# A change to a kernel

A Trainium2 kernel in raw Bass. Each change is traced through the code before it is run; then its result is given, and at the end why.

## The inputs

The reference program's inputs, by name, type and shape:

~~~text
x: float32 [8, 56, 128]
ctx_1024: float32 [8, 1500, 128]
g_xattn: float32 [1]
g_ffn: float32 [1]
L0_xattn_w_q: float32 [128, 1024]
L0_xattn_w_k: float32 [128, 1024]
L0_xattn_w_v: float32 [128, 1024]
L0_xattn_w_o: float32 [1024, 128]
L0_ffn_router_w: float32 [128, 14]
L0_ffn_rms_w: float32 [14, 128]
L0_ffn_w1: float32 [14, 128, 256]
L0_ffn_w2: float32 [14, 256, 128]
L0_ffn_rms_w_s: float32 [2, 128]
L0_ffn_w1_s: float32 [2, 128, 256]
L0_ffn_w2_s: float32 [2, 256, 128]
~~~

## The kernel

This version passes the check below. Parts that the changes do not touch are left out, as marked.

~~~python
from contextlib import ExitStack
import concourse.bass as bass
from concourse import mybir
FP32 = mybir.dt.float32
FP32R = mybir.dt.float32r
BF16 = mybir.dt.bfloat16
INT32 = mybir.dt.int32
ACT = mybir.ActivationFunctionType
ALU = mybir.AluOpType
AX = mybir.AxisListType
B, Q, D = 8, 56, 128
KEYS = 1500
HEADS, HEAD = 16, 64
INNER = HEADS * HEAD
ROUTED, SHARED, HIDDEN = 14, 2, 256
EXPERTS = ROUTED + SHARED
TOKENS = B * Q
P = 128
PAIRS = B // 2
ROWS = 2 * Q
SLOT = 64
BANK = 512
KC = 12
KP = KEYS // KC
CHUNKS = INNER // P
GROUPS = HEADS // 4
SCALE = HEAD ** -0.5
MASKED = -10000.0
LN_EPS = 1e-5
RMS_EPS = 1.1920929e-07
GATE_EPS = 1e-9
SCORE_LIMIT = 4900.0
CTX_COLS = KEYS * D // P
GUARD_LIMIT = SCORE_LIMIT ** 2 / (2 * SCALE ** 2 * D * P)
def head_of(group, i):
    return 8 * (group // 2) + 2 * i + group % 2
RING_JOBS = (
    [f"A{g}" for g in range(GROUPS)]
    + [f"K{s}" for s in range(8)] + ["xnT"] + [f"K{s}" for s in range(8, HEADS)]
    + [f"M{g}" for g in range(GROUPS)]
)
for _t in range(PAIRS):
    RING_JOBS += [f"P{_t}.{half}" for half in range(2)]
    RING_JOBS += [f"C{_t}.{bb}.{odd}" for bb in range(2) for odd in range(2)]
RING_BANKS = 4
WARM_PRODUCTS = 38
SPLIT_PRODUCTS = 10
LOOP_FROM = 4
UNROLL = 6
LOOP_STEPS = (EXPERTS - LOOP_FROM) // UNROLL
G_HEAD_STEPS = 4
G_BATCH_STEPS = 1 + HEADS * G_HEAD_STEPS
SPLIT_JOBS = [j for j in RING_JOBS if j[0] in "AP"]
ACT_JOBS = [j for j in RING_JOBS if j in SPLIT_JOBS or j[0] == "C"
            or (j != "xnT" and int(j.lstrip("KM")) % 2 == 0)]
DVE_JOBS = [j for j in RING_JOBS if j in SPLIT_JOBS or j not in ACT_JOBS]
STACK = SLOT + Q
def build(nc, A, out):
    ctx = ExitStack()
    with ctx:
        def sb(name, shape, dt=FP32):
            return ctx.enter_context(nc.sbuf_tensor(name, shape, dt))
        def pb(name, shape, dt=FP32):
            return ctx.enter_context(nc.psum_tensor(name, shape, dt))
        def sem(name):
            return ctx.enter_context(nc.semaphore(name))
        wkq_space = sb("wkq_space", [P, 2 * INNER])
        wkq = wkq_space[:, :].rearrange("p (n w c d) -> p n w c d", n=2, w=2, c=CHUNKS // 2)
        wvo = sb("wvo", [P, 2, CHUNKS, D])
        wvT, wo = wvo[:, 0, :, :], wvo[:, 1, :, :]
        A_hi = sb("A_hi", [P, HEADS, D], FP32R)
        A_lo = sb("A_lo", [P, HEADS, D], FP32R)
        M = wkq_space[:, :].rearrange("p (h d) -> p h d", h=HEADS)
# ... lines 74 to 76 left out
        xnT = sb("xnT", [P, B, SLOT])
# ... lines 78 to 91 left out
        hidden = [hidden_slots[:, s, :, :] for s in range(2)]
        square_junk = sb("square_junk", [P, CTX_COLS], BF16)
        ident = sb("ident", [P, P])
        mask_full = sb("mask_full", [P, Q])
        mask = sb("mask", [P, Q], FP32R)
        ident_r = sb("ident_r", [P, P], FP32R)
        causal_all = sb("causal_all", [Q, KC, 5])
        row_max = sb("row_max", [P, HEADS])
        row_sum = sb("row_sum", [P, HEADS])
# ... lines 101 to 111 left out
        guard_parts = sb("guard_parts", [P, GROUPS + B])
        guard_max = sb("guard_max", [P, 2])
        guard_pair = sb("guard_pair", [1, 2])
        guard_prod = sb("guard_prod", [1, 1])
        guard_ok = sb("guard_ok", [1, 1], INT32)
# ... lines 117 to 127 left out
        half = sb("half", [ROWS, PAIRS])
# ... lines 129 to 152 left out
        moe = h_rows
        def lay(space, at, rows, n):
            return space[0:rows, at:at + n]
        key_space = keyproj[:, :, :].rearrange("p h n -> p (h n)")
# ... lines 157 to 171 left out
        g_attn_dram = nc.dram_tensor("g_attn_dram", [TOKENS, D], FP32, kind="Internal").ap()
        ring = pb("ring", [P, RING_BANKS, BANK])
        score_ps = pb("score_ps", [P, 2, BANK])
        attn_ps = pb("attn_ps", [P, BANK])
        misc_ps = pb("misc_ps", [P, BANK])
        first_tiles = (PAIRS - 1) * ROWS
        h_parts = [(range(PAIRS - 1), slice(0, first_tiles), misc_ps),
                   ([PAIRS - 1], slice(first_tiles, TOKENS), attn_ps)]
        def logit_col(t):
            return first_tiles + t * ROUTED
# ... lines 182 to 202 left out
        S = {n: sem(n) for n in names}
        wkq_loaded = [sem(f"wkq_loaded{n}") for n in range(2)]
        ctx_loaded = [sem(f"ctx_loaded{n}") for n in range(B // 2)]
        def bank_of(job):
            return RING_JOBS.index(job) % RING_BANKS
        def evacuated(job):
            if job in DVE_JOBS:
                return S["dve_drained"], DVE_JOBS.index(job) + 1
            return S["act_drained"], ACT_JOBS.index(job) + 1
        def wait_bank_free(pe, job):
            n = RING_JOBS.index(job)
            if n >= RING_BANKS:
                pe.wait_ge(*evacuated(RING_JOBS[n - RING_BANKS]))
        def wait_filled(eng, job):
            eng.wait_ge(S["ring_filled"], RING_JOBS.index(job) + 1)
        def bank(job, cols=BANK, rows=P):
            return ring[0:rows, bank_of(job), 0:cols]
# ... lines 220 to 239 left out
        def _(sp):
            def context(n):
                batches = slice(2 * n, 2 * n + 2)
                sp.dma_start(ctx_all[:, batches, :],
                             A["ctx_1024"][batches, :, :].rearrange("b k d -> b (k d)")
                             .rearrange("b (p c) -> p b c", p=P)).then_inc(ctx_loaded[n], 16)
            for n in range(2):
                sp.dma_start(wkq[:, n, :, :, :], A["wkq"][:, n, :, :, :]).then_inc(wkq_loaded[n], 16)
            sp.dma_start(ctx_headT[:, :], A["ctx_headT"]).then_inc(S["ctx_headT_loaded"], 16)
            sp.dma_start(x_rows[:, :, :], A["x_rows"]).then_inc(S["x_loaded"], 16)
            sp.dma_start(columns[:, :], A["columns"]).then_inc(S["columns_loaded"], 16)
            sp.dma_start(ctx_head[:, :, :], A["ctx_head"]).then_inc(S["ctx_head_loaded"], 16)
            sp.dma_start(w1[:, 0:SHARED, :], A["w1_shared"]).then_inc(S["w1_shared_loaded"], 16)
            sp.dma_start(wvo[:, :, :, :], A["wvo"]).then_inc(S["wvo_loaded"], 16)
            for n in range(B // 2):
                context(n)
            sp.dma_start(w1[:, SHARED:EXPERTS, :], A["w1"]).then_inc(S["w1_loaded"], 16)
            sp.dma_start(w2[:, 0:SHARED, :, :], A["w2_shared"]).then_inc(S["w2_shared_loaded"], 16)
            sp.dma_start(w2[:, SHARED:EXPERTS, :, :], A["w2"]).then_inc(S["w2_loaded"], 16)
            out_rows = out.rearrange("b q d -> (b q) d").rearrange("(t p) d -> p t d", p=ROWS)
            for t in range(PAIRS):
                sp.wait_ge(S["result_ready"], t + 1)
                sp.dma_start(out_rows[:, t, :], moe[:, t, :]).then_inc(S["stored"], 16)
            sp.wait_ge(S["stored"], 16 * PAIRS)
        @block.gpsimd
        def _(pool):
            nc.gpsimd.memset(ident[:, :], 0.0).then_inc(S["ident_zero"], 1)
            nc.gpsimd.memset(minus_half[:, :], -0.5)
            pool.wait_ge(S["ident_zero"], 1)
            nc.gpsimd.affine_select(out=ident[:, :], in_=ident[:, :], compare_op=ALU.not_equal,
                                    fill=1.0, base=0, pattern=[[-1, P]], channel_multiplier=1)\
                .then_inc(S["ident_ready"], 1)
            nc.gpsimd.memset(mask_full[:, :], 0.0)
            nc.gpsimd.memset(causal_all[:, :, :], 0.0).then_inc(S["causal_zero"], 1)
            nc.gpsimd.memset(xnT[:, :, :], 0.0).then_inc(S["slots_zero"], 1)
            nc.gpsimd.memset(probs[:, :, :, :], 0.0).then_inc(S["probs_zero"], 1)
            pool.wait_ge(S["causal_zero"], 1)
            for s in range(2):
                rows = mask_full[s * SLOT:(s + 1) * SLOT, :]
                nc.gpsimd.affine_select(out=rows, in_=rows, compare_op=ALU.is_ge, fill=MASKED / SCALE,
                                        base=0, pattern=[[-1, Q]], channel_multiplier=1)\
                    .then_inc(S["causal_slots"], 1)
                pool.wait_ge(S["causal_slots"], s + 1)
            nc.gpsimd.affine_select(out=causal_all[:, :, :], in_=causal_all[:, :, :],
                                    compare_op=ALU.is_ge, fill=MASKED, base=0,
                                    pattern=[[-1, KC], [-KC, 5]], channel_multiplier=1)
            nc.gpsimd.tensor_copy(mask[:, :], mask_full[:, :])
            pool.wait_ge(S["ident_ready"], 1)
            nc.gpsimd.tensor_copy(ident_r[:, :], ident[:, :]).then_inc(S["causal_ready"], 1)
            nc.gpsimd.iota(rank[:, :, :], pattern=[[0, PAIRS], [-1, ROUTED]], base=ROUTED,
                           channel_multiplier=0, allow_small_or_imprecise_dtypes=True)
            nc.gpsimd.memset(half[:, :], 0.5).then_inc(S["moe_consts_ready"], 1)
            pool.wait_ge(S["moe_consts_ready"], 1)
            pool.wait_ge(S["ln1_var_ready"], 1)
            nc.gpsimd.tensor_tensor(ln_rstd[:, :], ln_var[:, :], minus_half[:, :], ALU.pow)\
                .then_inc(S["ln1_rstd_ready"], 1)
            def scale_w1(slot, e, weights, factors):
# ... lines 297 to 299 left out
                nc.gpsimd.tensor_tensor(w1_hi[slot][:, :], weights, scale, ALU.mult)\
                    .then_inc(S["w1_hi_ready"], 1)
                pool.wait_ge(S["w1_hi_ready"], e + 1)
                pool.wait_ge(S["w1_full_ready"], e + 1)
                nc.gpsimd.tensor_tensor(w1_lo[slot][:, :], w1_full[:, :],
                                        w1_hi[slot][:, :].bitcast(FP32), ALU.subtract)\
                    .then_inc(S["w1_scaled_ready"], 1)
            def scale_w1_static(e):
                if e:
                    pool.wait_ge(S["w1_scaled_ready"], e)
                scale_w1(e % 2, e, w1[:, e, :], rms_cols[:, e:e + 1])
            pool.wait_ge(S["xn_ready"], 1)
            pool.wait_ge(S["ctx_head_loaded"], 16)
            nc.gpsimd.tensor_copy(ctx_hi[:, :, :], ctx_head[:, :, :])\
                .then_inc(S["ctx_hi_ready"], 1)
# ... lines 315 to 328 left out
            nc.gpsimd.tensor_tensor(h_scale[:, 0:PAIRS - 1], h_base[:, 0:PAIRS - 1],
                                    minus_half[:, 0:PAIRS - 1], ALU.pow)\
                .then_inc(S["g_h_scale_ready"], 1)
            pool.wait_ge(S["ratio_square_ready"], 1)
            nc.gpsimd.tensor_tensor(ratio[:, :], ratio_square[:, :], half[:, :], ALU.pow)\
                .then_inc(S["ratio_ready"], 1)
            pool.wait_ge(S["w1_loaded"], 16)
            pool.wait_ge(S["hidden_filled"], 1)
            scale_w1_static(2)
            pool.wait_ge(S["hidden_filled"], 2)
            scale_w1_static(3)
            with pool.Fori(0, LOOP_STEPS) as i:
                for u in range(UNROLL):
                    e = i * UNROLL + (LOOP_FROM + u)
                    pool.wait_ge(S["hidden_filled"], e - 1)
                    pool.wait_ge(S["w1_scaled_ready"], e)
                    scale_w1((LOOP_FROM + u) % 2, e,
                             w1[:, bass.ds(e, 1), :].rearrange("p a f -> p (a f)"),
                             rms_cols[:, bass.ds(e, 1)])
        @block.tensor
        def _(pe):
            pe.wait_ge(S["warm_ready"], 1)
            def keep_warm(products, dst):
                for _n in range(products):
                    nc.tensor.matmul(dst, warm[:, :], warm[:, :], start=True, stop=True)
            keep_warm(WARM_PRODUCTS, misc_ps[:, 0:P])
            pe.wait_ge(S["ident_ready"], 1)
            for g in range(GROUPS):
                n = g // 2
                if g % 2 == 0:
                    pe.wait_ge(wkq_loaded[n], 16)
                wait_bank_free(pe, f"A{g}")
                r = HEAD * (g % 2)
                for i in range(4):
                    c = head_of(g, i) // 2 - 4 * n
                    last = nc.tensor.matmul(ring[:, bank_of(f"A{g}"), i * D:(i + 1) * D],
                                            wkq[r:r + HEAD, n, 0, c, :], wkq[r:r + HEAD, n, 1, c, :],
                                            start=True, stop=True)
                last.then_inc(S["ring_filled"], 1)
            def project_keys(s):
                job = f"K{s}"
                if s % 4 == 0:
                    pe.wait_ge(*evacuated(f"A{s // 4}"))
                if s == 0:
                    pe.wait_ge(S["ctx_headT_hi_ready"], 1)
                    pe.wait_ge(S["ctx_headT_lo_ready"], 1)
                wait_bank_free(pe, job)
                sums = ring[:, bank_of(job), 0:B * Q]
                nc.tensor.matmul(sums, A_hi[:, s, :], ctx_headT_hi[:, :], start=True, stop=False)
                nc.tensor.matmul(sums, A_hi[:, s, :], ctx_headT_lo[:, :], start=False, stop=False)
                nc.tensor.matmul(sums, A_lo[:, s, :], ctx_headT_hi[:, :], start=False, stop=True)\
                    .then_inc(S["ring_filled"], 1)
            for s in range(8):
                project_keys(s)
            pe.wait_ge(S["xn_ready"], 1)
            wait_bank_free(pe, "xnT")
            for t in range(PAIRS):
                last = nc.tensor.transpose(ring[:, bank_of("xnT"), t * ROWS:(t + 1) * ROWS],
                                           xn_rows[:, t, :], ident[0:ROWS, 0:ROWS])
            last.then_inc(S["ring_filled"], 1)
            def scores(t, half):
                if t:
                    pe.wait_ge(S["shifted_ready"], 2 * (t - 1) + half + 1)
                nc.tensor.matmul(score_ps[:, half, 0:8 * Q], ident_r[:, :],
                                 mask[:, :].unsqueeze(1).to_broadcast([P, 8, Q]),
                                 start=True, stop=False)
                for bb in range(2):
                    b = 2 * t + bb
                    last = nc.tensor.matmul(
                        score_ps[bb * SLOT:(bb + 1) * SLOT, half, 0:8 * Q],
                        xnT[:, b, :], keyproj[:, 8 * half:8 * half + 8, b * Q:(b + 1) * Q],
                        start=False, stop=True)
                last.then_inc(S["scores_ready"], 1)
            for s in range(8, 11):
                project_keys(s)
            pe.wait_ge(*evacuated("xnT"))
            pe.wait_ge(S["causal_ready"], 1)
            for s in (6, 7):
                pe.wait_ge(*evacuated(f"K{s}"))
            scores(0, 0)
            for s in range(11, HEADS):
                project_keys(s)
            def transpose_probs(t):
                for half in range(2):
                    pe.wait_ge(S["probs_ready"], 2 * t + half + 1)
                    job = f"P{t}.{half}"
                    wait_bank_free(pe, job)
                    for i in range(4):
                        h = 8 * half + 2 * i
                        last = nc.tensor.transpose(
                            ring[:, bank_of(job), i * P:(i + 1) * P],
                            probs[:, t % 2, h:h + 2, :].rearrange("p h s -> p (h s)"), ident[:, :])
                    last.then_inc(S["ring_filled"], 1)
            def mix_context(t, bb):
                cols = slice(bb * Q, (bb + 1) * Q)
                for n, (weights, moving) in enumerate(((ctx_hi, probs_hi), (ctx_lo, probs_hi),
                                                       (ctx_hi, probs_lo))):
                    for half in range(2):
                        if bb == 0 and n == 0:
                            pe.wait_ge(S["act_drained"], ACT_JOBS.index(f"P{t}.{half}") + 1)
                        if bb == 0 and n == 2:
                            pe.wait_ge(S["dve_drained"], DVE_JOBS.index(f"P{t}.{half}") + 1)
                    for odd in range(2):
                        job = f"C{t}.{bb}.{odd}"
                        if n == 0:
                            wait_bank_free(pe, job)
                        rows = slice(odd * SLOT, odd * SLOT + Q)
                        last = nc.tensor.matmul(ring[:, bank_of(job), 0:8 * Q],
                                                weights[rows, 2 * t + bb, :], moving[rows, :, cols],
                                                start=(n == 0), stop=(n == 2))
                        if n == 2:
                            last.then_inc(S["ring_filled"], 1)
            def attention_out(t):
                if t == 0:
                    pe.wait_ge(*evacuated("M3"))
                    pe.wait_ge(*evacuated("M2"))
                else:
                    pe.wait_ge(S["x1_ready"], t)
                for odd in range(2):
                    for bb in range(2):
                        pe.wait_ge(*evacuated(f"C{t}.{bb}.{odd}"))
                    for c in range(HEADS // 2):
                        s = 2 * c + odd
                        last = nc.tensor.matmul(attn_ps[0:ROWS, 0:D], mixT[:, s, :], M[:, s, :],
                                                start=(s == 0), stop=(s == HEADS - 1))
                last.then_inc(S["attn_done"], 1)
            def transpose_rows(part, filled):
                tiles, cols, sums = h_parts[part]
                for t in tiles:
                    last = nc.tensor.transpose(sums[:, t * ROWS:(t + 1) * ROWS], h_rows[:, t, :],
                                               ident[0:ROWS, 0:ROWS])
                last.then_inc(filled, 1)
            pe.wait_ge(S["wvo_loaded"], 16)
            for g in range(GROUPS):
                if g == 2:
                    for s in (14, 15):
                        pe.wait_ge(*evacuated(f"K{s}"))
                    scores(0, 1)
                wait_bank_free(pe, f"M{g}")
                r = HEAD * (g % 2)
                for i in range(4):
                    c = head_of(g, i) // 2
                    last = nc.tensor.matmul(ring[:, bank_of(f"M{g}"), i * D:(i + 1) * D],
                                            wvT[r:r + HEAD, c, :], wo[r:r + HEAD, c, :],
                                            start=True, stop=True)
                last.then_inc(S["ring_filled"], 1)
            for t in range(PAIRS):
                transpose_probs(t)
                if t == PAIRS - 1:
                    pe.wait_ge(S["guard_max_ready"], 1)
                    for k in range(2):
                        last = nc.tensor.transpose(misc_ps[0:1, k * P:(k + 1) * P],
                                                   guard_max[:, k:k + 1], ident[:, :])
                    last.then_inc(S["guard_rows_ready"], 1)
                    pe.wait_ge(S["shifted_ready"], 2 * PAIRS)
                    keep_warm(SPLIT_PRODUCTS, score_ps[:, 0, 0:P])
                if t == 0:
                    pe.wait_ge(S["ctx_lo_ready"], 1)
                if t + 1 < PAIRS:
                    scores(t + 1, 0)
                for bb in range(2):
                    mix_context(t, bb)
                if t + 1 < PAIRS:
                    scores(t + 1, 1)
                if t == PAIRS - 1:
                    pe.wait_ge(S["guard_ready"], 1)
                    ok = pe.value_load(guard_ok[0:1, 0:1], min_val=0, max_val=1)
                    pe.wait_ge(S["h_ready"], PAIRS - 1)
                    transpose_rows(0, S["hT_filled"])
                attention_out(t)
            with pe.If(ok < 1):
                with pe.Fori(0, B) as b:
                    pe.wait_ge(S["g_batch_ready"], b + 1)
                    pe.wait_ge(S["g_ctx_loaded"], (b + 1) * 16)
# ... lines 503 to 556 left out
            def output_tile(dst, slot, t, w2_chunk):
                for c in range(2):
                    last = nc.tensor.matmul(dst, hidden[slot][:, c, t * ROWS:(t + 1) * ROWS],
                                            w2_chunk(c), start=(c == 0), stop=(c == 1))
                return last
            def expert_output(place, slot, w2_chunk):
                for t in range(PAIRS):
                    last = output_tile(out_banks[place][0:ROWS, t * D:(t + 1) * D], slot, t, w2_chunk)
                last.then_inc(S["expert_done"], 1)
            def static_w2(e):
                return lambda c: w2[:, e, c, :]
# ... lines 568 to 608 left out
        def _(act):
            act.wait_ge(S["warm_ready"], 1)
            nc.scalar.activation(table_probe[:, :], warm[0:1, 0:1], ACT.Exp)\
                .then_inc(S["table_loaded"], 1)
            def evacuate_own(jobs):
                for job in jobs:
                    if job in ACT_JOBS:
                        dst, src = evacuation(job)
                        wait_filled(act, job)
                        nc.scalar.activation(dst[0], src, ACT.Copy).then_inc(S["act_drained"], 1)
            def square_sum(n, column, src):
                if n:
                    act.wait_ge(S["squares_done"], n)
                rows, cols = src.shape[0], src.shape[1]
                nc.scalar.activation(square_junk[0:rows, 0:cols], src, ACT.Square,
                                     accum_out=guard_parts[0:rows, column:column + 1])\
                    .then_inc(S["squares_done"], 1)
            def context_squares(batches):
                for b in batches:
                    act.wait_ge(ctx_loaded[b // 2], 16)
                    square_sum(GROUPS + b, GROUPS + b, ctx_all[:, b, :])
            def softmax_exp(t, half):
                p = probs[:, t % 2, 8 * half:8 * half + 8, 0:Q]
                act.wait_ge(S["shifted_ready"], 2 * t + half + 1)
                nc.scalar.activation(p, p, ACT.Exp, scale=SCALE).then_inc(S["exp_ready"], 1)
            evacuate_own(["A0"])
            act.wait_ge(S["ctx_headT_loaded"], 16)
            nc.scalar.activation(ctx_headT_hi[:, :], ctx_headT[:, :], ACT.Copy)\
                .then_inc(S["ctx_headT_hi_ready"], 1)
            evacuate_own(["A1", "A2", "A3", "K0"])
            for g in range(GROUPS):
                evacuate_own([f"K{2 * g + 2}"])
                act.wait_ge(*evacuated(f"A{g}"))
                square_sum(g, g, A_hi[:, 4 * g:4 * g + 4, :].rearrange("p h d -> p (h d)")
                           .bitcast(FP32))
            evacuate_own(["K10", "K12"])
            softmax_exp(0, 0)
            evacuate_own(["K14", "M0"])
            act.wait_ge(S["columns_loaded"], 16)
            act.wait_ge(S["table_loaded"], 1)
            nc.scalar.activation(tanh_col[:, :], gate_col[:, :], ACT.Tanh).then_inc(S["tanh_ready"], 1)
            evacuate_own(["M2"])
            softmax_exp(0, 1)
            context_squares([0, 1])
            for t in range(PAIRS):
                evacuate_own([f"P{t}.{half}" for half in range(2)])
                evacuate_own([f"C{t}.{bb}.{odd}" for bb in range(2) for odd in range(2)])
                for half in range(2):
                    if t + 1 < PAIRS:
                        softmax_exp(t + 1, half)
                context_squares([[2, 3], [4, 5], [6, 7], []][t])
            def round_rows(part, filled, ready):
                _tiles, cols, sums = h_parts[part]
                act.wait_ge(filled, part + 1)
                nc.scalar.activation(hT_hi[:, cols], sums[:, cols], ACT.Copy).then_inc(ready, 1)
            round_rows(0, S["hT_filled"], S["hT_hi_ready"])
            act.wait_ge(S["guard_ready"], 1)
            ok = act.value_load(guard_ok[0:1, 0:1], min_val=0, max_val=1)
            with act.If(ok < 1):
# ... lines 668 to 703 left out
            def copy_rows(part):
                _tiles, cols, sums = h_parts[part]
                act.wait_ge(S["hT_ready"], part + 1)
                nc.scalar.activation(hT[:, cols], sums[:, cols], ACT.Copy)\
                    .then_inc(S["hT_full_ready"], 1)
# ... lines 709 to 715 left out
            def silu(slot):
                nc.scalar.activation(hidden[slot], ring[:, 2 * slot:2 * slot + 2, 0:TOKENS],
                                     ACT.Silu).then_inc(S["hidden_ready"], 1)
# ... lines 719 to 734 left out
        def _(dve):
            steps = [0]
            def then_wait(instruction):
                steps[0] += 1
                instruction.then_inc(S["vector_steps"], 1)
                dve.wait_ge(S["vector_steps"], steps[0])
            def evacuate_own(jobs):
                for job in jobs:
                    if job in DVE_JOBS:
                        dst, src = evacuation(job)
                        if job in SPLIT_JOBS:
                            dve.wait_ge(S["act_drained"], ACT_JOBS.index(job) + 1)
                            nc.vector.tensor_tensor(dst[1], src, dst[0].bitcast(FP32), ALU.subtract)\
                                .then_inc(S["dve_drained"], 1)
                        else:
                            wait_filled(dve, job)
                            nc.vector.tensor_copy(dst[0], src).then_inc(S["dve_drained"], 1)
            def moments(rows):
                for t in range(PAIRS):
                    last = nc.vector.bn_stats(ln_stats[:, t, :], rows[:, t, :])
                then_wait(last)
                for t in range(PAIRS):
                    last = nc.vector.bn_aggr(ln_mv[:, t, :], ln_stats[:, t, :])
                then_wait(last)
            nc.vector.memset(warm[:, :], 0.0).then_inc(S["warm_ready"], 1)
            evacuate_own(["A0"])
            dve.wait_ge(S["ctx_headT_hi_ready"], 1)
            nc.vector.tensor_tensor(ctx_headT_lo[:, :], ctx_headT[:, :],
                                    ctx_headT_hi[:, :].bitcast(FP32), ALU.subtract)\
                .then_inc(S["ctx_headT_lo_ready"], 1)
            evacuate_own(["A1"])
            dve.wait_ge(S["x_loaded"], 16)
            moments(x_rows)
            nc.vector.tensor_scalar(ln_var[:, :], ln_mv[:, :, 1], LN_EPS, None, ALU.add)\
                .then_inc(S["ln1_var_ready"], 1)
            evacuate_own(["A2", "A3", "K1"])
            dve.wait_ge(S["ln1_rstd_ready"], 1)
            for t in range(PAIRS):
                last = nc.vector.tensor_scalar(xn_rows[:, t, :], x_rows[:, t, :], ln_mv[:, t, 0:1],
# ... lines 774 to 777 left out
            def half_heads(half):
                return slice(8 * half, 8 * half + 8)
            def per_head(column, half):
                return column[:, half_heads(half)].unsqueeze(2).to_broadcast([P, 8, Q])
            def softmax_shift(t, halves=(0, 1)):
                sums = [score_ps[:, half, 0:8 * Q].rearrange("p (h k) -> p h k", h=8)
                        for half in range(2)]
                for half in halves:
                    dve.wait_ge(S["scores_ready"], 2 * t + half + 1)
                    last = nc.vector.tensor_reduce(row_max[:, half_heads(half)], sums[half], AX.X,
                                                   ALU.max)
                then_wait(last)
                if t >= 2:
                    dve.wait_ge(S["ring_filled"], RING_JOBS.index(f"P{t - 2}.1") + 1)
                for half in halves:
                    nc.vector.tensor_tensor(probs[:, t % 2, half_heads(half), 0:Q], sums[half],
                                            per_head(row_max, half), ALU.subtract)\
                        .then_inc(S["shifted_ready"], 1)
            def softmax_normalise(t, halves=(0, 1)):
                for half in halves:
                    dve.wait_ge(S["exp_ready"], 2 * t + half + 1)
                    last = nc.vector.tensor_reduce(row_sum[:, half_heads(half)],
                                                   probs[:, t % 2, half_heads(half), 0:Q], AX.X, ALU.add)
                then_wait(last)
                heads = slice(8 * halves[0], 8 * halves[-1] + 8)
                then_wait(nc.vector.reciprocal(row_inv[:, heads], row_sum[:, heads]))
                for half in halves:
                    p = probs[:, t % 2, half_heads(half), 0:Q]
                    nc.vector.tensor_tensor(p, p, per_head(row_inv, half), ALU.mult)\
                        .then_inc(S["probs_ready"], 1)
            def first_residual(t):
                dve.wait_ge(S["attn_done"], t + 1)
                nc.vector.scalar_tensor_tensor(out=x1[:, t, :], in0=attn_ps[0:ROWS, 0:D],
                                               scalar=tanh_col[0:ROWS, 0:1], in1=x_rows[:, t, :],
                                               op0=ALU.mult, op1=ALU.add)\
                    .then_inc(S["x1_ready"], 1)
            def second_moments(tiles, after_step=then_wait):
                for t in tiles:
                    last = nc.vector.bn_stats(ln_stats[:, t, :], x1[:, t, :])
# ... lines 817 to 823 left out
            def normalised(t):
                return nc.vector.tensor_scalar(h_rows[:, t, :], x1[:, t, :], ln_mv[:, t, 0:1],
                                               h_scale[:, t:t + 1], ALU.subtract, ALU.mult)
            def subtract_hi(part, hi_ready, ready):
                _tiles, cols, sums = h_parts[part]
                dve.wait_ge(hi_ready, part + 1)
                nc.vector.tensor_tensor(hT_lo[:, cols], sums[:, cols], hT_hi[:, cols].bitcast(FP32),
                                        ALU.subtract).then_inc(ready, 1)
            evacuate_own(["K3", "K5", "K7", "xnT", "K9"])
            softmax_shift(0, [0])
            evacuate_own(["K11", "K13", "K15"])
            softmax_normalise(0, [0])
            evacuate_own(["M1"])
            softmax_shift(0, [1])
            evacuate_own(["M3"])
            softmax_normalise(0, [1])
            dve.wait_ge(S["tanh_ready"], 1)
            nc.vector.tensor_copy(gates[:, 0:SHARED, :], tanh_col[0:ROWS, 1:2].unsqueeze(2)
                                  .to_broadcast([ROWS, SHARED, PAIRS]))
            for t in range(PAIRS):
                if t == PAIRS - 1:
                    dve.wait_ge(S["squares_done"], GROUPS + B)
                    nc.vector.tensor_reduce(guard_max[:, 0:1], guard_parts[:, 0:GROUPS], AX.X, ALU.max)
                    nc.vector.tensor_reduce(guard_max[:, 1:2], guard_parts[:, GROUPS:GROUPS + B],
                                            AX.X, ALU.max).then_inc(S["guard_max_ready"], 1)
                evacuate_own([f"P{t}.{half}" for half in range(2)])
                if t == PAIRS - 1:
                    dve.wait_ge(S["guard_rows_ready"], 1)
                    then_wait(nc.vector.tensor_reduce(
                        guard_pair[:, :], misc_ps[0:1, 0:2 * P].rearrange("p (k n) -> p k n", k=2),
                        AX.X, ALU.max))
                    then_wait(nc.vector.tensor_tensor(guard_prod[:, :], guard_pair[:, 0:1],
                                                      guard_pair[:, 1:2], ALU.mult))
                    nc.vector.tensor_scalar(guard_ok[:, :], guard_prod[:, :], GUARD_LIMIT, None,
                                            ALU.is_lt).then_inc(S["guard_ready"], 1)
                if t + 1 < PAIRS:
                    softmax_shift(t + 1, [0])
                    softmax_shift(t + 1, [1])
# ... lines 862 to 864 left out
                    dve.wait_ge(S["h_scale_ready"], t)
                    normalised(t - 1).then_inc(S["h_ready"], 1)
                if t == PAIRS - 1:
                    dve.wait_ge(S["guard_ready"], 1)
                    ok = dve.value_load(guard_ok[0:1, 0:1], min_val=0, max_val=1)
                    subtract_hi(0, S["hT_hi_ready"], S["hT_ready"])
                first_residual(t)
# ... lines 872 to 922 left out
                def g_then_wait(instruction):
                    g_steps[0] += 1
                    instruction.then_inc(S["g_moment_steps"], 1)
                    dve.wait_ge(S["g_moment_steps"], g_steps[0])
# ... lines 927 to 942 left out
            def wide(col):
                return col[:, :].unsqueeze(2).to_broadcast([ROWS, PAIRS, ROUTED])
# ... lines 945 to 950 left out
            def static_gate(e):
                return lambda t: gates[:, e, t:t + 1]
# ... lines 953 to 1016 left out
    def by_head(w):
        return w.reshape(D, CHUNKS, P).transpose(2, 1, 0)
    def by_chunk(w):
        return w.reshape(CHUNKS, P, D).transpose(1, 0, 2)
    def by_expert(w1):
        return w1.transpose(1, 0, 2)
    def by_expert_chunk(w2):
        return w2.reshape(-1, 2, P, D).transpose(2, 0, 1, 3)
    i = {name: np.asarray(a) for name, a in inputs.items()}
    head = i["ctx_1024"][:, :Q, :]
    rows = head.transpose(1, 0, 2)
# ... lines 1028 to 1043 left out
def kernel(**inputs):
# ... lines 1045 to 1050 left out
    for name, a in layouts(inputs).items():
        a = _np.ascontiguousarray(a)
        arrays[f"in_{name}_dram"] = a
        args[name] = nc.dram_tensor(f"in_{name}_dram", a.shape, _mybir.dt.from_np(a.dtype),
                                    kind="ExternalInput").ap()
    out = nc.dram_tensor("out_0_dram", (B, Q, D), _mybir.dt.float32, kind="ExternalOutput").ap()
# ... lines 1057 to 1060 left out
~~~

## The check

Each version is built for the chip and then run in the instruction-level simulator with its race detector on. The run must end, and the outputs must be finite and agree with the reference within bounds. A version can fail by a data race, a semaphore race, a deadlock, NaN or inf, wrong values, a read of memory that it has not written, or a refusal by the build. The simulator fills memory that was never written with NaN and refuses most reads of bytes that still belong to an earlier tile. The race detector takes semaphore waits and drains, with what follows from them, as order. Queue order serves between TensorE's matmuls and transposes, except in the row-tile case below; on another engine it does not order a compute instruction's write after an earlier compute instruction's read, whatever the distance. It also counts as data races, when nothing orders them, two engines on one PSUM bank and 32-partition quadrant, reads included; two matmuls from different row tiles of one tiling mode into one bank and quadrant; and two Pool instructions in which different Q7 cores both read or both write the same 16 partitions, the cores being counted from each operand's start partition. A wait on an engine's compute instruction covers its earlier compute instructions. Most reads of SBUF or PSUM bytes last written under another tensor's name are refused, padding included.

## Change 1, to the kernel above

~~~diff
--- before.py
+++ after.py
@@ -29,14 +29,15 @@
 LN_EPS = 1e-5
 RMS_EPS = 1.1920929e-07
 GATE_EPS = 1e-9
+MASK_FACTOR = 25.0
 SCORE_LIMIT = 4900.0
 CTX_COLS = KEYS * D // P
 GUARD_LIMIT = SCORE_LIMIT ** 2 / (2 * SCALE ** 2 * D * P)
 def head_of(group, i):
     return 8 * (group // 2) + 2 * i + group % 2
 RING_JOBS = (
-    [f"A{g}" for g in range(GROUPS)]
-    + [f"K{s}" for s in range(8)] + ["xnT"] + [f"K{s}" for s in range(8, HEADS)]
+    ["A0", "A1"] + [f"K{s}" for s in range(4)] + ["A2", "A3"]
+    + [f"K{s}" for s in range(4, 8)] + ["xnT"] + [f"K{s}" for s in range(8, HEADS)]
     + [f"M{g}" for g in range(GROUPS)]
 )
 for _t in range(PAIRS):
@@ -45,6 +46,7 @@
 RING_BANKS = 4
 WARM_PRODUCTS = 38
 SPLIT_PRODUCTS = 10
+FOLD_PRODUCTS = 10
 LOOP_FROM = 4
 UNROLL = 6
 LOOP_STEPS = (EXPERTS - LOOP_FROM) // UNROLL
@@ -52,7 +54,7 @@
 G_BATCH_STEPS = 1 + HEADS * G_HEAD_STEPS
 SPLIT_JOBS = [j for j in RING_JOBS if j[0] in "AP"]
 ACT_JOBS = [j for j in RING_JOBS if j in SPLIT_JOBS or j[0] == "C"
-            or (j != "xnT" and int(j.lstrip("KM")) % 2 == 0)]
+            or j == "K15" or (j != "xnT" and int(j.lstrip("KM")) % 2 == 0)]
 DVE_JOBS = [j for j in RING_JOBS if j in SPLIT_JOBS or j not in ACT_JOBS]
 STACK = SLOT + Q
 def build(nc, A, out):
@@ -92,9 +94,8 @@
         hidden = [hidden_slots[:, s, :, :] for s in range(2)]
         square_junk = sb("square_junk", [P, CTX_COLS], BF16)
         ident = sb("ident", [P, P])
-        mask_full = sb("mask_full", [P, Q])
-        mask = sb("mask", [P, Q], FP32R)
-        ident_r = sb("ident_r", [P, P], FP32R)
+        mask = sb("mask", [P, Q], BF16)
+        ident_mask = sb("ident_mask", [P, P], BF16)
         causal_all = sb("causal_all", [Q, KC, 5])
         row_max = sb("row_max", [P, HEADS])
         row_sum = sb("row_sum", [P, HEADS])
@@ -243,9 +244,9 @@
                 sp.dma_start(ctx_all[:, batches, :],
                              A["ctx_1024"][batches, :, :].rearrange("b k d -> b (k d)")
                              .rearrange("b (p c) -> p b c", p=P)).then_inc(ctx_loaded[n], 16)
-            for n in range(2):
-                sp.dma_start(wkq[:, n, :, :, :], A["wkq"][:, n, :, :, :]).then_inc(wkq_loaded[n], 16)
+            sp.dma_start(wkq[:, 0, :, :, :], A["wkq"][:, 0, :, :, :]).then_inc(wkq_loaded[0], 16)
             sp.dma_start(ctx_headT[:, :], A["ctx_headT"]).then_inc(S["ctx_headT_loaded"], 16)
+            sp.dma_start(wkq[:, 1, :, :, :], A["wkq"][:, 1, :, :, :]).then_inc(wkq_loaded[1], 16)
             sp.dma_start(x_rows[:, :, :], A["x_rows"]).then_inc(S["x_loaded"], 16)
             sp.dma_start(columns[:, :], A["columns"]).then_inc(S["columns_loaded"], 16)
             sp.dma_start(ctx_head[:, :, :], A["ctx_head"]).then_inc(S["ctx_head_loaded"], 16)
@@ -269,23 +270,25 @@
             nc.gpsimd.affine_select(out=ident[:, :], in_=ident[:, :], compare_op=ALU.not_equal,
                                     fill=1.0, base=0, pattern=[[-1, P]], channel_multiplier=1)\
                 .then_inc(S["ident_ready"], 1)
-            nc.gpsimd.memset(mask_full[:, :], 0.0)
+            nc.gpsimd.memset(mask[:, :], 0.0)
+            nc.gpsimd.memset(ident_mask[:, :], 0.0)
             nc.gpsimd.memset(causal_all[:, :, :], 0.0).then_inc(S["causal_zero"], 1)
             nc.gpsimd.memset(xnT[:, :, :], 0.0).then_inc(S["slots_zero"], 1)
             nc.gpsimd.memset(probs[:, :, :, :], 0.0).then_inc(S["probs_zero"], 1)
             pool.wait_ge(S["causal_zero"], 1)
             for s in range(2):
-                rows = mask_full[s * SLOT:(s + 1) * SLOT, :]
-                nc.gpsimd.affine_select(out=rows, in_=rows, compare_op=ALU.is_ge, fill=MASKED / SCALE,
+                rows = mask[s * SLOT:(s + 1) * SLOT, :]
+                nc.gpsimd.affine_select(out=rows, in_=rows, compare_op=ALU.is_ge, fill=MASKED / SCALE / MASK_FACTOR,
                                         base=0, pattern=[[-1, Q]], channel_multiplier=1)\
                     .then_inc(S["causal_slots"], 1)
                 pool.wait_ge(S["causal_slots"], s + 1)
             nc.gpsimd.affine_select(out=causal_all[:, :, :], in_=causal_all[:, :, :],
                                     compare_op=ALU.is_ge, fill=MASKED, base=0,
                                     pattern=[[-1, KC], [-KC, 5]], channel_multiplier=1)
-            nc.gpsimd.tensor_copy(mask[:, :], mask_full[:, :])
-            pool.wait_ge(S["ident_ready"], 1)
-            nc.gpsimd.tensor_copy(ident_r[:, :], ident[:, :]).then_inc(S["causal_ready"], 1)
+            nc.gpsimd.affine_select(out=ident_mask[:, :], in_=ident_mask[:, :],
+                                    compare_op=ALU.not_equal, fill=MASK_FACTOR, base=0,
+                                    pattern=[[-1, P]], channel_multiplier=1)\
+                .then_inc(S["causal_ready"], 1)
             nc.gpsimd.iota(rank[:, :, :], pattern=[[0, PAIRS], [-1, ROUTED]], base=ROUTED,
                            channel_multiplier=0, allow_small_or_imprecise_dtypes=True)
             nc.gpsimd.memset(half[:, :], 0.5).then_inc(S["moe_consts_ready"], 1)
@@ -353,18 +356,28 @@
                     nc.tensor.matmul(dst, warm[:, :], warm[:, :], start=True, stop=True)
             keep_warm(WARM_PRODUCTS, misc_ps[:, 0:P])
             pe.wait_ge(S["ident_ready"], 1)
-            for g in range(GROUPS):
-                n = g // 2
-                if g % 2 == 0:
-                    pe.wait_ge(wkq_loaded[n], 16)
-                wait_bank_free(pe, f"A{g}")
-                r = HEAD * (g % 2)
+            def fold(n, kind, left, right):
+                groups = (2 * n, 2 * n + 1)
+                for g in groups:
+                    wait_bank_free(pe, f"{kind}{g}")
                 for i in range(4):
-                    c = head_of(g, i) // 2 - 4 * n
-                    last = nc.tensor.matmul(ring[:, bank_of(f"A{g}"), i * D:(i + 1) * D],
-                                            wkq[r:r + HEAD, n, 0, c, :], wkq[r:r + HEAD, n, 1, c, :],
-                                            start=True, stop=True)
-                last.then_inc(S["ring_filled"], 1)
+                    for g in groups:
+                        rows = slice(HEAD * (g % 2), HEAD * (g % 2) + HEAD)
+                        c = head_of(g, i) // 2
+                        last = nc.tensor.matmul(ring[:, bank_of(f"{kind}{g}"), i * D:(i + 1) * D],
+                                                left(rows, c), right(rows, c), start=True, stop=True)
+                        if i == 3:
+                            last.then_inc(S["ring_filled"], 1)
+            def fold_keys(n):
+                pe.wait_ge(wkq_loaded[n], 16)
+                fold(n, "A", lambda rows, c: wkq[rows, n, 0, c - 4 * n, :],
+                     lambda rows, c: wkq[rows, n, 1, c - 4 * n, :])
+            def fold_values(n):
+                if n == 0:
+                    pe.wait_ge(S["wvo_loaded"], 16)
+                fold(n, "M", lambda rows, c: wvT[rows, c, :], lambda rows, c: wo[rows, c, :])
+            fold_keys(0)
+            keep_warm(FOLD_PRODUCTS, misc_ps[:, 0:P])
             def project_keys(s):
                 job = f"K{s}"
                 if s % 4 == 0:
@@ -378,7 +391,10 @@
                 nc.tensor.matmul(sums, A_hi[:, s, :], ctx_headT_lo[:, :], start=False, stop=False)
                 nc.tensor.matmul(sums, A_lo[:, s, :], ctx_headT_hi[:, :], start=False, stop=True)\
                     .then_inc(S["ring_filled"], 1)
-            for s in range(8):
+            for s in range(4):
+                project_keys(s)
+            fold_keys(1)
+            for s in range(4, 8):
                 project_keys(s)
             pe.wait_ge(S["xn_ready"], 1)
             wait_bank_free(pe, "xnT")
@@ -389,9 +405,11 @@
             def scores(t, half):
                 if t:
                     pe.wait_ge(S["shifted_ready"], 2 * (t - 1) + half + 1)
-                nc.tensor.matmul(score_ps[:, half, 0:8 * Q], ident_r[:, :],
-                                 mask[:, :].unsqueeze(1).to_broadcast([P, 8, Q]),
-                                 start=True, stop=False)
+                for bb in range(2):
+                    nc.tensor.matmul(score_ps[bb * SLOT:(bb + 1) * SLOT, half, 0:8 * Q],
+                                     ident_mask[:, bb * SLOT:(bb + 1) * SLOT],
+                                     mask[:, :].unsqueeze(1).to_broadcast([P, 8, Q]),
+                                     start=True, stop=False)
                 for bb in range(2):
                     b = 2 * t + bb
                     last = nc.tensor.matmul(
@@ -399,14 +417,14 @@
                         xnT[:, b, :], keyproj[:, 8 * half:8 * half + 8, b * Q:(b + 1) * Q],
                         start=False, stop=True)
                 last.then_inc(S["scores_ready"], 1)
-            for s in range(8, 11):
+            for s in range(8, 10):
                 project_keys(s)
             pe.wait_ge(*evacuated("xnT"))
             pe.wait_ge(S["causal_ready"], 1)
             for s in (6, 7):
                 pe.wait_ge(*evacuated(f"K{s}"))
             scores(0, 0)
-            for s in range(11, HEADS):
+            for s in range(10, HEADS):
                 project_keys(s)
             def transpose_probs(t):
                 for half in range(2):
@@ -458,20 +476,12 @@
                     last = nc.tensor.transpose(sums[:, t * ROWS:(t + 1) * ROWS], h_rows[:, t, :],
                                                ident[0:ROWS, 0:ROWS])
                 last.then_inc(filled, 1)
-            pe.wait_ge(S["wvo_loaded"], 16)
-            for g in range(GROUPS):
-                if g == 2:
-                    for s in (14, 15):
-                        pe.wait_ge(*evacuated(f"K{s}"))
-                    scores(0, 1)
-                wait_bank_free(pe, f"M{g}")
-                r = HEAD * (g % 2)
-                for i in range(4):
-                    c = head_of(g, i) // 2
-                    last = nc.tensor.matmul(ring[:, bank_of(f"M{g}"), i * D:(i + 1) * D],
-                                            wvT[r:r + HEAD, c, :], wo[r:r + HEAD, c, :],
-                                            start=True, stop=True)
-                last.then_inc(S["ring_filled"], 1)
+            fold_values(0)
+            for s in (13, 15):
+                pe.wait_ge(*evacuated(f"K{s}"))
+            scores(0, 1)
+            fold_values(1)
+            scores(1, 0)
             for t in range(PAIRS):
                 transpose_probs(t)
                 if t == PAIRS - 1:
@@ -484,7 +494,7 @@
                     keep_warm(SPLIT_PRODUCTS, score_ps[:, 0, 0:P])
                 if t == 0:
                     pe.wait_ge(S["ctx_lo_ready"], 1)
-                if t + 1 < PAIRS:
+                if 0 < t < PAIRS - 1:
                     scores(t + 1, 0)
                 for bb in range(2):
                     mix_context(t, bb)
@@ -631,32 +641,31 @@
                 p = probs[:, t % 2, 8 * half:8 * half + 8, 0:Q]
                 act.wait_ge(S["shifted_ready"], 2 * t + half + 1)
                 nc.scalar.activation(p, p, ACT.Exp, scale=SCALE).then_inc(S["exp_ready"], 1)
-            evacuate_own(["A0"])
             act.wait_ge(S["ctx_headT_loaded"], 16)
             nc.scalar.activation(ctx_headT_hi[:, :], ctx_headT[:, :], ACT.Copy)\
                 .then_inc(S["ctx_headT_hi_ready"], 1)
-            evacuate_own(["A1", "A2", "A3", "K0"])
+            evacuate_own(["A0", "A1", "K0", "K2", "A2", "A3"])
             for g in range(GROUPS):
-                evacuate_own([f"K{2 * g + 2}"])
+                evacuate_own([f"K{2 * g + 4}"])
                 act.wait_ge(*evacuated(f"A{g}"))
                 square_sum(g, g, A_hi[:, 4 * g:4 * g + 4, :].rearrange("p h d -> p (h d)")
                            .bitcast(FP32))
-            evacuate_own(["K10", "K12"])
-            softmax_exp(0, 0)
-            evacuate_own(["K14", "M0"])
             act.wait_ge(S["columns_loaded"], 16)
             act.wait_ge(S["table_loaded"], 1)
             nc.scalar.activation(tanh_col[:, :], gate_col[:, :], ACT.Tanh).then_inc(S["tanh_ready"], 1)
+            evacuate_own(["K12"])
+            softmax_exp(0, 0)
+            evacuate_own(["K14", "K15", "M0"])
+            context_squares([0])
+            softmax_exp(0, 1)
             evacuate_own(["M2"])
-            softmax_exp(0, 1)
-            context_squares([0, 1])
             for t in range(PAIRS):
                 evacuate_own([f"P{t}.{half}" for half in range(2)])
                 evacuate_own([f"C{t}.{bb}.{odd}" for bb in range(2) for odd in range(2)])
                 for half in range(2):
                     if t + 1 < PAIRS:
                         softmax_exp(t + 1, half)
-                context_squares([[2, 3], [4, 5], [6, 7], []][t])
+                context_squares([[1, 2], [3, 4], [5, 6], [7]][t])
             def round_rows(part, filled, ready):
                 _tiles, cols, sums = h_parts[part]
                 act.wait_ge(filled, part + 1)
@@ -757,17 +766,16 @@
                     last = nc.vector.bn_aggr(ln_mv[:, t, :], ln_stats[:, t, :])
                 then_wait(last)
             nc.vector.memset(warm[:, :], 0.0).then_inc(S["warm_ready"], 1)
-            evacuate_own(["A0"])
             dve.wait_ge(S["ctx_headT_hi_ready"], 1)
             nc.vector.tensor_tensor(ctx_headT_lo[:, :], ctx_headT[:, :],
                                     ctx_headT_hi[:, :].bitcast(FP32), ALU.subtract)\
                 .then_inc(S["ctx_headT_lo_ready"], 1)
-            evacuate_own(["A1"])
+            evacuate_own(["A0", "A1"])
             dve.wait_ge(S["x_loaded"], 16)
             moments(x_rows)
             nc.vector.tensor_scalar(ln_var[:, :], ln_mv[:, :, 1], LN_EPS, None, ALU.add)\
                 .then_inc(S["ln1_var_ready"], 1)
-            evacuate_own(["A2", "A3", "K1"])
+            evacuate_own(["K1", "K3"])
             dve.wait_ge(S["ln1_rstd_ready"], 1)
             for t in range(PAIRS):
                 last = nc.vector.tensor_scalar(xn_rows[:, t, :], x_rows[:, t, :], ln_mv[:, t, 0:1],
@@ -829,14 +837,14 @@
                 dve.wait_ge(hi_ready, part + 1)
                 nc.vector.tensor_tensor(hT_lo[:, cols], sums[:, cols], hT_hi[:, cols].bitcast(FP32),
                                         ALU.subtract).then_inc(ready, 1)
-            evacuate_own(["K3", "K5", "K7", "xnT", "K9"])
+            evacuate_own(["A2", "A3", "K5", "K7", "xnT", "K9"])
             softmax_shift(0, [0])
-            evacuate_own(["K11", "K13", "K15"])
+            evacuate_own(["K11", "K13"])
             softmax_normalise(0, [0])
+            softmax_shift(0, [1])
             evacuate_own(["M1"])
-            softmax_shift(0, [1])
+            softmax_normalise(0, [1])
             evacuate_own(["M3"])
-            softmax_normalise(0, [1])
             dve.wait_ge(S["tanh_ready"], 1)
             nc.vector.tensor_copy(gates[:, 0:SHARED, :], tanh_col[0:ROWS, 1:2].unsqueeze(2)
                                   .to_broadcast([ROWS, SHARED, PAIRS]))
~~~

### Trace

1. The diff, in order.
 - `MASK_FACTOR` and `FOLD_PRODUCTS` are new constants.
 - `RING_JOBS` becomes A0, A1, K0–K3, A2, A3, K4–K7, xnT, K8–K15, M0–M3, so ring banks move.
 - `K15` joins `ACT_JOBS` and leaves `DVE_JOBS`.
 - `mask_full`, FP32R `mask` and `ident_r` give way to BF16 `mask` and `ident_mask`.
 - SP: the `ctx_headT` load moves between the two `wkq` loads.
 - Pool: memsets and selects act directly on `mask` and `ident_mask`; a wait on `ident_ready` goes.
 - PE: `fold` alternates two groups; key projections are split around `fold_keys(1)`; the mask product is split in two; scores(0,1) and scores(1,0) move.
 - ACT: evacuations, Tanh, exps and `context_squares` are reordered.
 - DVE: evacuations and the second half of softmax 0 are reordered.

2. Ring indices: A0, A1 are 0, 1; K0–K3 are 2–5; A2, A3 are 6, 7; K4–K7 are 8–11; xnT is 12; K8–K15 are 13–20; M0–M3 are 21–24; P0.0 is 25. Do the drain counters follow the code order? `ACT_JOBS` is A0, A1, K0, K2, A2, A3, K4, K6, K8, K10, K12, K14, K15, M0, M2, then P and C. ACT runs `["A0", "A1", "K0", "K2", "A2", "A3"]`, the loop's K4, K6, K8, K10, then K12, then K14, K15, M0, then M2: the same order. `DVE_JOBS` is A0, A1, K1, K3, A2, A3, K5, K7, xnT, K9, K11, K13, M1, M3, then P, and DVE runs exactly that. The lines of `evacuation` are left out.

3. Is `fold` a row-tile conflict? Groups 0 and 1 use rows 0–63 and 64–127, but A0 goes to bank 0 and A1 to bank 1; A2, A3 to banks 2, 3; M0, M1 to banks 1, 2; M2, M3 to banks 3, 0. The Trainium skill's PSUM page says different row tiles may not write one bank at the same time; here each pair writes two banks. Reuse across jobs passes `wait_bank_free`: A2 waits for K0, A3 for K1, M0 for K12, M1 for K13, M2 for K14, M3 for K15. `ring_filled` rises at i = 3 for the even group and then the odd, matching the indices.

4. Mask values and operands. `MASKED / SCALE / MASK_FACTOR` is -10000 × 8 / 25 = -3200, exact in bf16 (1.5625 × 2^11); 25 is exact too, and the product is -80000, as before. `ident_mask[:, bb*64:...]` gives 64 output rows in quadrants 0–1 or 2–3, contraction 128, so there is only one row tile. Each `start=True` clears only its own bank and quadrants, which the PSUM page of the Trainium skill describes, so the second does not wipe the first, and the following `start=False` products add. Both operands of the mask product are BF16 in SBUF. No conflict remains here.

5. Pool ordering: the memsets of `mask` and `ident_mask` precede the `causal_all` memset that raises `causal_zero`, and the wait on it covers them. The selects on `mask` are waited through `causal_slots`; the `ident_mask` select raises `causal_ready`, which PE waits for before scores(0, 0). Pool no longer reads `ident`, so the removed wait guarded nothing printed; PE has its own wait on `ident_ready`.

6. Do the moved early jobs cycle? K0 needs A0 drained on DVE and both `ctx_headT` parts; ACT makes the hi part first, DVE the lo part, then A0, A1. A2 needs K0 (ACT) and A3 needs K1 (DVE, after `moments`). K4 waits for A1, K8 for A2, K12 for A3. K6 and K7 need A2 and A3 drained on DVE, which follows `xn_rows`, whose inputs need only Pool and x. xnT needs K4; K10 needs K7; K11 needs xnT; K15 needs K11, drained after `softmax_shift(0, [0])`, which needs scores(0, 0), issued before K10. This part moves forward.

7. Does scores(0, 1) see all its keys? It waits for K13 on DVE (covering K9, K11) and K15 on ACT (covering K8, K10, K12, K14). ACT reaches K15 after exp(0, 0), which needs only the first shift. DVE then runs shift(0, [1]) before M1; bank 2 is not needed by fold_values(1), so nothing waits in a circle. scores(1, 0) waits for `shifted_ready` ≥ 1, raised after half 0's last read. `scores_ready` goes 1, 2, 3 for (0,0), (0,1), (1,0); shift(1, [0]) waits for 3. The guard `0 < t < PAIRS - 1` issues scores(2,0) and scores(3,0) at t = 1, 2: no duplicate, none missing.

8. M overwrites `wkq_space`: ACT and DVE write M0 and M1 only after `ring_filled` 22 and 23, later in PE order than fold_keys(1), so the reads of `wkq` are complete.

9. `context_squares` now runs [0] before the loop and `[[1, 2], [3, 4], [5, 6], [7]][t]` within it. Counting `squares_done`: 4 groups, 5 after batch 0, 7 at the end of t = 0, 9 after t = 1, 11 after t = 2, and 12 only at the end of t = 3. Who needs 12, and when? DVE at t = 3 begins with `dve.wait_ge(S["squares_done"], GROUPS + B)`, that is 12, before `guard_max_ready` and before `evacuate_own` of P3.0 and P3.1.

10. Can ACT reach the twelfth square? At t = 3 ACT drains P3.0 and P3.1 once PE fills them, then does `evacuate_own([f"C{t}.{bb}.{odd}" ...])`, whose first wait is `ring_filled` for C3.0.0. That increment is attached in `mix_context(3, 0)` at n == 2, after `pe.wait_ge(S["dve_drained"], DVE_JOBS.index("P3.0") + 1)`. DVE has not drained P3.0, being held at `squares_done` 12. PE stops even earlier: after `transpose_probs(3)` it does `pe.wait_ge(S["guard_max_ready"], 1)`, raised only by DVE after that same wait.

11. The cycle is thus: ACT waits for C3.0.0 from PE; PE waits for `guard_max_ready` from DVE; DVE waits for `squares_done` 12; the twelfth increment stands behind ACT's C3 drains. Does another source raise `squares_done`? The printed increments are only in `square_sum`, called for 4 groups and 8 batches. The old lists finished batch 7 at t = 2, giving 12 before this point.

12. Weighing: the race candidates (interleaved row tiles, split mask product, moved scores) close by separate banks, quadrants or waits, and the values are exact. The ring of step 11 occurs on every schedule and stops PE, ACT and DVE in the last pair. The forecast is a hang.

Verdict before the run: it deadlocks (chance of passing: 2 in 100).

### Result

The version deadlocked.

~~~text
DeadlockException: Deadlock detected!
simulate(): machine quiescent with 44 timeline(s) still parked — deadlock:
  core 0 I-1262: parked on SemWait { wait: SyncWait { sync_type: semaphore, id: 119, ant_name: Some("ring_filled"), wait_mode: sem_ge_imm, wait_value: Some(46), wait_reg: None }, receive_overhead_ns: 8 }
  core 0 I-135: parked on SemWait { wait: SyncWait { sync_type: semaphore, id: 142, ant_name: Some("h_base_ready"), wait_mode: sem_ge_imm, wait_value: Some(4), wait_reg: None }, receive_overhead_ns: 35 }
  core 0 I-1585: parked on SemWait { wait: SyncWait { sync_type: semaphore, id: 133, ant_name: Some("squares_done"), wait_mode: sem_ge_imm, wait_value: Some(12), wait_reg: None }, receive_overhead_ns: 7 }
[cut]
~~~

## Trying a fix

Steps 9 to 11 found this. The message's `ring_filled` 46 is ACT's likely wait for C3.0.0, index 45; its `squares_done` 12 is DVE's at t = 3. A repair can finish batch 7 at t = 2; the list alone decides that. The message is cut.

~~~diff
--- before.py
+++ after.py
@@ -666,5 +666,5 @@
                     if t + 1 < PAIRS:
                         softmax_exp(t + 1, half)
-                context_squares([[1, 2], [3, 4], [5, 6], [7]][t])
+                context_squares([[1, 2], [3, 4], [5, 6, 7], []][t])
             def round_rows(part, filled, ready):
                 _tiles, cols, sums = h_parts[part]
~~~

The counts become 5, 7, 9 and 12, the last after t = 2. Before those squares ACT needs only the C2 drains and the exps of pair 3, whose shifts DVE makes at t = 2, before its wait for 12. The column and the wait inside `square_sum` stay in step, and no memory is added. What remains is a second fault in the moved scores, the split mask product or left-out lines; their printed waits look complete, so a pass is likely. Chance of passing: 90 in 100.

The patched version passed the check.

The pass confirms that twelve squares before DVE's last pair clear the hang; nothing was run on a chip. It is a cure, with no wait loosened. Batch 7 gives up its place after the C3 drains, so ACT's P3 drains stand behind three squares. The forecast's "needs only" is false: `act.wait_ge(ctx_loaded[b // 2], 16)` also precedes each square. Moving the guard on PE and DVE behind the last `mix_context` and the P3 drains is another place, untested.

## Why change 1 failed

The rule comes from the code: a wait must not have its last counted increment behind work that the waiter releases only after that wait. Before the change, the lists `[[2, 3], [4, 5], [6, 7], []]` kept the last trip free of squares and so protected the guard's wait. A chip would hang too; the Trainium skill's page on hangs names unsatisfiable semaphore waits as a cause.

The trace in hindsight. The real cause was reached. Step 9 decided it by the count, and steps 10 and 11 closed the cycle; these three hold. The result settles the doubt of step 11 about unseen increments of `squares_done`: the run lacked the twelfth. Steps 2 and 8 rest in part on the left-out `evacuation` lines. The patched version keeps the split mask product, the interleaved folds and the moved scores, and it passed, so the check found no race in them.

To carry over. When work that raises a counting semaphore is shifted to a later place, recount the semaphore at every wait on it, and check that the last increment the wait counts does not stand behind work which that waiter releases only after the wait.
